# A change to a kernel

A Trainium2 kernel in raw Bass. Each change is traced through the code before it is run; then its result is given, and at the end why.

## The kernel

This version passes the check below. Parts that the changes do not touch are left out, as marked.

~~~python
import itertools
import math
from contextlib import ExitStack, contextmanager
import concourse.bass as bass
from concourse import mybir
ALU = mybir.AluOpType
ACT = mybir.ActivationFunctionType
AX_X = mybir.AxisListType.X
F32 = mybir.dt.float32
F32R = mybir.dt.float32r
F16 = mybir.dt.float16
BF16 = mybir.dt.bfloat16
# ... lines 13 to 20 left out
EXP_LN = "natural_log_exp_and_others"
# ... lines 22 to 50 left out
def wait_item(eng, sem, step, ago=0):
# ... lines 52 to 60 left out
class Kernel:
# ... lines 62 to 70 left out
    def sb(self, name, shape, dt=F32):
        return self.ctx.enter_context(self.nc.sbuf_tensor(name, shape, dt))
    def sem(self, name):
        self.stage_sems.append(self.nc.alloc_semaphore(name))
        return self.stage_sems[-1]
# ... lines 76 to 87 left out
def stage_front(k, ends, x_cols, w, w_turned, atts, x_sb, gat, a_src_rows, log_rows):
    nc, P, T, N, E, H = k.nc, k.P, k.T, k.N, k.E, k.H
    G, R, W, RING, SUMS = k.groups, k.reach, k.span, 40, 3
# ... lines 91 to 95 left out
    K, M = w.shape[0] // 128, w.shape[1]
    CH = M // H
# ... lines 98 to 104 left out
    ROWS = G + 1
# ... lines 106 to 115 left out
    with k.stage("stage_front") as ctx:
        def sb(what, shape, dt=F32):
            return ctx.enter_context(nc.sbuf_tensor(f"{what}_fr", shape, dt))
# ... lines 119 to 122 left out
        x_high = gat.at("x1_high", [128, 2, K, P], F32R, gat.ROWS + 8 * K * M)
# ... lines 124 to 139 left out
        att = sb("att", [CH, 2, H])
# ... lines 141 to 513 left out
def stage_count_all(k):
    nc, P, T, N = k.nc, k.P, k.T, k.N
    name = "count_all"
    R = divisor(k.chunks, 8)
    groups = k.chunks // R
    batches = [(R * b // 3, R * (b + 1) // 3) for b in range(3)]
    with k.stage("stage_count_all") as ctx:
# ... lines 521 to 561 left out
        def _(act):
            act.sem_inc(sums_free, 2)
            def group(t, g):
                done = (t * groups + g) * R
                for b in range(len(batches) + 1):
                    if b < len(batches):
                        lo, hi = batches[b]
                        for r in range(lo, hi):
                            act.activation(distance[:, r], k.node_row[0:P, bass.ds(t * P, P)], ACT.Abs,
                                           bias=k.minus_targets[:, bass.ds(k.pad_left + g * R + r, 1)]).then_inc(distance_done, 1)
# ... lines 572 to 581 left out
            def save(t, slot):
                act.wait_ge(hot_free, (t + 1) * groups * R + R)
                act.copy(k.log_counts[:, t, :], sums(slot, 0, N)).then_inc(sums_free, 1)
# ... lines 585 to 596 left out
def stage_logs(k, log_rows):
    nc, P, T, N = k.nc, k.P, k.T, k.N
    with k.stage("stage_logs") as ctx:
        logs = ctx.enter_context(nc.sbuf_tensor("logs", [P, 2, N], F32))
# ... lines 601 to 617 left out
        def _(sp):
            sp.wait_ge(rows_done, T)
            for t in range(T):
                own = slice(t * P, (t + 1) * P)
                sp.dma_start(log_rows[own, own], plain_diag[:, t]).then_inc(diag_stored, 16)
            sp.wait_ge(diag_stored, 16 * T)
        @block.gpsimd
        def _(pool):
            pool.memset(least[:], LEAST_COUNT).then_inc(least_set, 1)
            pool.sem_inc(tile_done, 2)
            with pool.Fori(0, T // 2) as i:
                for slot in range(2):
                    t = i * 2 + slot
                    pool.wait_ge(tile_done, t + 1)
                    pool.tensor_tensor(loop_counts[:, slot], diag(t), k.ident[0:P, 0:P], ALU.add).then_inc(loops_added, 1)
        @block.scalar
        def _(act):
            act.preload_act_table_set(EXP_LN)
            act.wait_ge(least_set, 1)
            def step(s):
# ... lines 638 to 641 left out
                act.activation(loop_logs[:, s.slot], loop_counts[:, s.slot], ACT.Ln, bias=least[:]).then_inc(logs_ready, 1)
# ... lines 643 to 666 left out
class GatBuffers:
    def __init__(self, k, ctx, hidden):
# ... lines 669 to 675 left out
        places = [nc.sbuf_base + (-nc.sbuf_base) % 32]
        for size in sizes:
            places.append(places[-1] + size)
        ctx.enter_context(nc.sbuf_tensor("gat_room", [128, sum(sizes) // 4], F32))
# ... lines 680 to 692 left out
def stage_gat(k, gat, w2, bias1, atts, bias2, x, a_src_rows, log_rows, turned_w, next_w, next_source):
# ... lines 694 to 699 left out
    K = w2.shape[0] // 128
# ... lines 701 to 703 left out
    A = gat.EARLY
# ... lines 705 to 711 left out
    CH = (gat.hidden // H, w2.shape[1] // H)
    with k.stage("stage_gat") as ctx:
        def sb(what, shape, dt=F32):
            return ctx.enter_context(nc.sbuf_tensor(f"{what}_gat", shape, dt))
# ... lines 716 to 723 left out
        x_high = [gat.at(f"x_high{i}_gat", [128, K, P], F32R, work + i * gat.padded(8 * N) + slot) for i in range(2)]
# ... lines 725 to 744 left out
        max_done, early_exp_done, logs_done, shift_done, added, stats_done, moments_done, spread_done, deviation_done, \
            next_loaded, next_high_done, next_low_done = (
                k.sem(f"{what}_gat") for what in ("max_done", "early_exp_done", "logs_done", "shift_done", "added", "stats_done",
# ... lines 748 to 810 left out
        def _(sp):
# ... lines 812 to 815 left out
            def store_logs(t):
                for a, b in ((0, t * P), ((t + 1) * P, N)):
                    for lo, hi in row_parts(P) if b > a else ():
                        sp.dma_start(log_rows[t * P + lo:t * P + hi, a:b], k.log_counts[lo:hi, t, a:b]).then_inc(logs_stored, 16)
# ... lines 820 to 947 left out
        def _(act):
# ... lines 949 to 953 left out
            def save_turned(u):
# ... lines 955 to 961 left out
                act.copy(probs_t_slot(u).rearrange("p (b c) n -> p b (c n)", c=2), turned(u)).then_inc(probs_saved, 1)
            def save_out(u):
# ... lines 964 to 967 left out
                act.activation(result, out_bank(u), ACT.Copy, scale=inverse[:, column(u)]).then_inc(final_done, 1)
            def copy_out(u):
# ... lines 970 to 973 left out
                act.copy(out_cols[:, pair % 2], cols_bank(pair)).then_inc(out_copied, 1)
# ... lines 975 to 982 left out
            def cut_w(c):
                if c % 2 == 0:
                    act.wait_ge(w_loaded[c // 2], 16)
                act.copy(w_high[:, c], w_rows[:, c]).then_inc(w_high_done, 1)
            def cut_next(c):
                if c == 0:
                    act.wait_ge(next_loaded, 16)
                act.copy(next_w[1][:, c], next_w[0][:, c]).then_inc(next_high_done, 1)
# ... lines 991 to 1015 left out
            def cut_x(t):
                act.wait_ge(y_done, t + 1)
                act.copy(x_high[t % 2][:], y_slots[t % 2][:]).then_inc(x_high_done, 1)
            def save_h(t):
                act.wait_ge(h_summed, t + 1)
                act.copy(h2[:, t], h_bank(t)).then_inc(h_saved, 1)
            def save_src(t):
                act.wait_ge(a_turned, t + 1)
                act.copy(a_src_t[:, own_cols(t)], a_bank(t))
                act.activation(a_low_t[:, own_cols(t)], a_bank(t), ACT.Copy, scale=NEG_SLOPE).then_inc(a_saved, 1)
            def save_spread(j):
# ... lines 1027 to 1029 left out
                act.activation(gat.pair[0:P, 0, 1, a:b], spread_bank(j), ACT.Copy, scale=NEG_SLOPE).then_inc(spread_saved, 1)
# ... lines 1031 to 1082 left out
        def _(dve):
            def ramp(u):
# ... lines 1085 to 1097 left out
                dve.scalar_tensor_tensor(probs[:, u % PROBS], gat.pair[0:P, head % 2, 0], (gat.gap1, gap2)[layer][:, t, head:head + 1],
                                         gat.pair[0:P, head % 2, 1], ALU.add, ALU.max).then_inc(ramp_done, 1)
            def mask(u):
                t = place(u)[2]
                dve.wait_ge(ramp_done, u + 1)
                dve.tensor_tensor_reduce(probs[:, u % PROBS], probs[:, u % PROBS], k.log_counts[:, t],
                                         -1.0, -FLOOR, ALU.add, ALU.min, neg_max[:, column(u)]).then_inc(masked, 1)
            def safe(u):
                dve.wait_ge(exp_done, u + 1)
                dve.tensor_scalar(sums_safe[:, column(u)], sums[:, column(u)], TINY, None, ALU.add).then_inc(sum_safe, 1)
# ... lines 1108 to 1110 left out
            def safe_pair(u):
                both = slice(u % COLUMNS, u % COLUMNS + 2)
                dve.wait_ge(exp_done, u + 2)
                dve.tensor_scalar(sums_safe[:, both], sums[:, both], TINY, None, ALU.add).then_inc(sum_safe, 2)
# ... lines 1115 to 1157 left out
            def shift_early():
# ... lines 1159 to 1161 left out
                dve.tensor_tensor(early_shift[:], early_max[:], early_logs[:], ALU.subtract).then_inc(shift_done, 1)
                dve.wait_ge(shift_done, 1)
# ... lines 1164 to 1169 left out
            def spread_early():
# ... lines 1171 to 1174 left out
                dve.tensor_scalar(early_spread[:], gat.moments[:, :, 1], EPS, None, ALU.add).then_inc(spread_done, 1)
# ... lines 1176 to 1182 left out
            def weigh_atts(t):
# ... lines 1184 to 1188 left out
                for i, (weighed, done) in enumerate(((src_weighed, src_done), (dst_weighed, dst_done))):
                    if t >= 1:
                        dve.wait_ge(done, t)
                    dve.tensor_tensor(h_att[:, i], h2[:, t], att_rows[:, i], ALU.mult).then_inc(weighed, 1)
# ... lines 1193 to 1204 left out
            dve.tensor_scalar(gap2[:], a_all[:, :, 1], 1.0 - NEG_SLOPE, None, ALU.mult).then_inc(gap_done, 1)
            attend(1)
class LayerBuffers:
    def __init__(self, k, ctx, gat, base, hidden):
        nc, P, T, N, D, H = k.nc, k.P, k.T, k.N, k.D, k.H
        C, W, CH = D // 128, 2 * P, D // H
# ... lines 1211 to 1214 left out
        self.k_high, self.k_low = base, base + 4 * C * N
        self.w1 = base + 8 * C * N
        self.wk = gat.HIDDEN
        self.x_high = self.wk + 2 * weight
# ... lines 1219 to 1221 left out
        self.y, self.v_rows = gat.ROWS, gat.ROWS + gat.HALF
# ... lines 1223 to 1231 left out
        ctx.enter_context(nc.sbuf_tensor("layer_room", [128, (self.e + 8 * D - base) // 4], F32))
    def at(self, name, shape, dt, place):
        return self.nc.alloc_sbuf_tensor_at(name, shape, dt, offset=place)
    def halves(self, name, ins, outs, place):
        high = self.at(f"{name}_high", [128, ins, outs], F32R, place)
        low = self.at(f"{name}_low", [128, ins, outs], F32R, place + 4 * ins * outs)
        rows = self.at(f"{name}_rows", [128, ins, outs], F32, place + 4 * ins * outs)
        return rows, high, low
def three_passes(pe, out, x_high, x_low, w_high, w_low, first, last):
    pe.matmul(out, w_high, x_high, start=first, stop=False)
# ... lines 1242 to 1248 stand in the diff
    SCALE = float(CH) ** -0.5
    closing = k.layer == 0
    A = gat.EARLY
    LATE = range(A, T)
    def sb(what, shape, dt=F32):
        return ctx.enter_context(nc.sbuf_tensor(f"{what}_qkv{k.layer}", shape, dt))
    def at(what, shape, dt, place):
        return places.at(f"{what}_qkv{k.layer}", shape, dt, place)
    x_high, x_low = (at(what, [128, 2, C, W], F32R, place) for what, place in (("x_high", places.x_high), ("x_low", places.x_low)))
    q = at("q", [128, C, W], F32, places.q)
    bias, scaled_bias = sb("bias", [128, C]), sb("scaled_bias", [128, C])
    bias_loaded, bias_scaled, high_done, low_done, q_summed, k_summed, v_summed, q_saved, q_high_done, \
        q_low_done, k_high_done, k_low_done, v_saved = (
            k.sem(f"{what}_qkv{k.layer}") for what in ("bias_loaded", "bias_scaled", "high_done", "low_done", "q_summed",
# ... lines 1263 to 1268 stand in the diff
        e = at("e", [P, 2, D], F32, places.e)
        neg_max, sums, shift, logs_of = (sb(what, [P, T]) for what in ("neg_max", "sums", "shift", "logs_of"))
        stats, moments = sb("stats", [P, T - A, 6]), sb("moments", [P, T - A, 2])
        spread, deviation, inverse = (sb(what, [P, T - A]) for what in ("spread", "deviation", "inverse"))
        max_done, exp_done, logs_done, shift_done, added, stats_done, moments_done, spread_done, deviation_done, \
            inverse_done, normed, turned, cols_saved, rows_stored = (
                k.sem(f"{what}_qkv{k.layer}") for what in (
                    "max_done", "exp_done", "logs_done", "shift_done", "added", "stats_done", "moments_done", "spread_done",
# ... lines 1277 to 1292 left out
    def nodes(s):
        return slice(s * W, (s + 1) * W)
    def project_sync(sp):
        for j in range(loaded, 3):
            for c in range(C):
                sp.dma_start(weights[j][0][:, c], sources[j][c * 128:(c + 1) * 128, :]).then_inc(w_loaded[j][c], 16)
            if j == loaded:
                sp.dma_start(bias[:], bq.rearrange("(c p) -> p c", p=128), allow_slow_non_contiguous=True
                             ).then_inc(bias_loaded, 16)
        if loaded == 3:
            sp.dma_start(bias[:], bq.rearrange("(c p) -> p c", p=128), allow_slow_non_contiguous=True
                         ).then_inc(bias_loaded, 16)
        def store_rows(t):
            sp.wait_ge(normed, t + 1)
            for a, b in row_parts(P):
                sp.dma_start(x_rows[t * P + a:t * P + b, :], gat.y[a:b, t, :]).then_inc(rows_stored, 16)
        def load_logs(t):
            for a, b in row_parts(P):
                sp.dma_start(logs[a:b, t], log_rows[t * P + a:t * P + b, :]).then_inc(prefetched, 16)
        if closing:
            for t in range(T):
# ... lines 1314 to 1319 stand in the diff
    def project_tensor(pe):
        def turn(t):
            pe.wait_ge(normed, t + 1)
            if t >= 2:
                pe.wait_ge(cols_saved, t - 1)
            for c in range(C):
                block_t = pe.transpose(turn_bank(t)[:, c * P:(c + 1) * P], gat.y[:, t, c * 128:(c + 1) * 128], k.ident[0:P, 0:P])
            block_t.then_inc(turned, 1)
# ... lines 1328 to 1330 left out
        def by_columns(i, s):
            _, high, low = weights[i]
# ... lines 1333 to 1359 left out
        for s in range(CHUNKS):
            by_columns(0, s)
            if closing and s == 0:
# ... lines 1363 to 1365 left out
            if closing and s == 1:
                turn(4)
                turn(5)
            if closing and s == 2:
# ... lines 1370 to 1373 left out
            if closing and s == 1:
                turn(6)
                turn(7)
        return by_rows
    def project_scalar(act):
        def cut_x(s):
            if s >= 2:
                act.wait_ge(v_summed, s - 1)
# ... lines 1382 to 1389 stand in the diff
            for c in range(C):
                if j >= loaded:
                    act.wait_ge(w_loaded[j][c], 16)
                act.copy(high[:, c], rows[:, c]).then_inc(w_high_done, 1)
        def save_k(s):
            act.wait_ge(k_summed, s + 1)
            act.copy(like_banks(k_high[:, :, nodes(s)]), by_feature(0)).then_inc(k_high_done, 1)
        def save_q(s):
# ... lines 1398 to 1402 left out
            for o in range(C):
                saved = act.activation(q[:, o], product(1, o), ACT.Identity, bias=scaled_bias[:, o:o + 1], scale=SCALE)
            saved.then_inc(q_saved, 1)
            act.wait_ge(q_saved, s + 1)
            act.copy(q_chunks[s][:, 0], q[:]).then_inc(q_high_done, 1)
        def save_last_v(t):
            act.wait_ge(v_summed, CHUNKS + t)
            act.copy(v_rows[:, T - 2 + t, :], v_bank(CHUNKS - 1, t)).then_inc(v_saved, 1)
# ... lines 1411 to 1415 left out
        def save_cols(t):
            act.wait_ge(turned, t + 1)
            act.copy(x[:, :, t * P:(t + 1) * P], turn_bank(t).rearrange("p (c n) -> p c n", n=P)).then_inc(cols_saved, 1)
# ... lines 1419 to 1430 left out
        if closing:
# ... lines 1432 to 1441 left out
            act.preload_act_table_set("sqrt_and_others")
# ... lines 1443 to 1446 left out
            act.preload_act_table_set(EXP_LN)
# ... lines 1448 to 1452 left out
            save_cols(6)
            save_cols(7)
            cut_x(3)
            save_k(2)
            save_q(2)
            save_cols(8)
            save_cols(9)
# ... lines 1460 to 1470 stand in the diff
                if s + 2 < CHUNKS:
                    cut_x(s + 2)
                save_v(s)
        for s in range(CHUNKS - 2, CHUNKS):
            save_k(s)
            save_q(s)
            if s < CHUNKS - 1:
# ... lines 1478 to 1485 stand in the diff
            if s > 0:
                dve.wait_ge(high_done, (s + 1) * C)
                dve.tensor_tensor(x_low[:, s % 2], x[:, :, nodes(s)], x_high[:, s % 2].bitcast(F32), ALU.subtract
                                  ).then_inc(low_done, C)
        def lower_w(j):
            rows, high, low = weights[j]
            for c in range(C):
                dve.wait_ge(w_high_done, (j - ready) * C + c + 1)
                dve.tensor_tensor(low[:, c], rows[:, c], high[:, c].bitcast(F32), ALU.subtract).then_inc(w_low_done, 1)
        def scale_bias():
            dve.wait_ge(bias_loaded, 16)
            dve.tensor_scalar(scaled_bias[:], bias[:], SCALE, None, ALU.mult).then_inc(bias_scaled, 1)
        def cut_k(s):
            dve.wait_ge(k_high_done, s + 1)
            dve.tensor_tensor(like_banks(k_low[:, :, nodes(s)]), by_feature(0), like_banks(k_high[:, :, nodes(s)].bitcast(F32)),
# ... lines 1501 to 1506 left out
        def add(t):
            dve.scalar_tensor_tensor(gat.y[:, t], gat.g[:, t], shift[:, t:t + 1], gat.y[:, t], ALU.add, ALU.add).then_inc(added, 1)
# ... lines 1509 to 1511 left out
        def measure_late():
            dve.wait_ge(logs_done, 1)
            dve.wait_ge(max_done, len(LATE))
            dve.tensor_tensor(shift[:, A:T], neg_max[:, A:T], logs_of[:, A:T], ALU.subtract).then_inc(shift_done, 1)
            dve.wait_ge(shift_done, 1)
# ... lines 1517 to 1525 left out
            dve.tensor_scalar(spread[:], moments[:, :, 1], EPS, None, ALU.add).then_inc(spread_done, 1)
# ... lines 1527 to 1530 left out
        def normalise(t):
            if t < A:
                mean, scale = gat.moments[:, t, 0:1], gat.inverse[:, t:t + 1]
            else:
                mean, scale = moments[:, t - A, 0:1], inverse[:, t - A:t - A + 1]
            dve.tensor_scalar(gat.y[:, t], gat.y[:, t], mean, scale, ALU.subtract, ALU.mult).then_inc(normed, 1)
        if closing:
# ... lines 1538 to 1553 left out
            invert()
            for t in LATE:
                normalise(t)
            cut_k(1)
            lower_x(2)
            cut_q(1)
            lower_x(3)
            cut_k(2)
# ... lines 1562 to 1572 stand in the diff
                lower_x(s + 2)
        for s in range(CHUNKS - 2, CHUNKS):
            cut_k(s)
            cut_q(s)
    return project_sync, project_tensor, project_scalar, project_vector
def attend_parts(k, ctx, places, q_chunks, k_high, k_low, v_rows, logs, log_rows, weights, sources, att, x_rows, ln_b, x_biased):
    nc, P, T, N, D, H = k.nc, k.P, k.T, k.N, k.D, k.H
    CH = D // H
    W = 2 * P
    UNITS, CHUNKS = T * H, T // 2
# ... lines 1583 to 1592 left out
    def sb(what, shape, dt=F32):
        return ctx.enter_context(nc.sbuf_tensor(f"{what}_att{k.layer}", shape, dt))
# ... lines 1595 to 1637 left out
    def attend_sync(sp):
        def load_logs(t):
            sp.wait_ge(masked, (t - KEPT + 1) * H)
            for a, b in row_parts(P):
                sp.dma_start(logs[a:b, t % KEPT], log_rows[t * P + a:t * P + b, :]).then_inc(logs_loaded[t % KEPT], 16)
        def load_x(i):
            for half in range(2):
                cols = slice(half * D // 2, (half + 1) * D // 2)
                sp.wait_ge(x_stored, 32 * (2 * i + half))
                for a, b in row_parts(P):
                    sp.dma_start(x_tile[a:b], x_rows[i * P + a:i * P + b, cols]).then_inc(x_loaded, 16)
                sp.wait_ge(x_added, 2 * i + half + 1)
                for a, b in row_parts(P):
                    sp.dma_start(x_biased[i * P + a:i * P + b, cols], x_tile[a:b]).then_inc(x_stored, 16)
        for r in range(T // 2):
# ... lines 1653 to 1659 left out
            if r == CHUNKS - 1:
                sp.wait_ge(scored, r * PER_CHUNK)
                sp.dma_start(weights[-1][0][:], sources[-1]).then_inc(last_rows_loaded, 16)
# ... lines 1663 to 1669 left out
    def attend_gpsimd(pool):
        if biased:
            pool.wait_ge(bias_loaded, 16)
        for i in range(2 * T if biased else 0):
            cols = slice(i % 2 * D // 2, (i % 2 + 1) * D // 2)
            pool.wait_ge(x_loaded, 32 * (i + 1))
            pool.tensor_tensor(x_tile[:], x_tile[:], bias_rows[:, cols], ALU.add).then_inc(x_added, 1)
# ... lines 1677 to 1739 left out
    def attend_scalar(act, save_last_v):
        def exponential(u):
            act.wait_ge(masked, u + 1)
            act.activation(probs[:, u % SLOTS], probs[:, u % SLOTS], ACT.Exp, scale=-1.0,
                           bias=neg_max[:, column(u)], accum_out=sums[:, column(u)]).then_inc(exp_done, 1)
        def save_turned(u):
            if u >= TURNED:
                act.wait_ge(summed, (u - TURNED) // 2 + 1)
            for j, (lo, hi) in enumerate(CUTS):
                act.wait_ge(piece_turned, u * PIECES + j + 1)
                act.copy(probs_t[:, u % TURNED, lo:hi].rearrange("p c n -> p (c n)"), turned(u, j)).then_inc(piece_saved, 1)
        def save_att(p):
# ... lines 1752 to 1755 left out
            act.copy(att[:, p % PER_TILE, t * P:(t + 1) * P], out_bank(p)).then_inc(att_saved, 1)
        def cut_w(i):
            rows, high, _, a, b = cuts[i]
            if i == 0:
                act.wait_ge(rows_loaded, 16 * (len(weights) - 1))
            if i == len(cuts) - late:
                act.wait_ge(last_rows_loaded, 16)
            act.copy(high[:, a:b], rows[:, a:b]).then_inc(w_high_done, 1)
# ... lines 1764 to 1780 left out
    def attend_vector(dve):
        def mask(u):
# ... lines 1783 to 1790 left out
            dve.tensor_tensor_reduce(probs[:, u % SLOTS], scores(u % 2), logs[:, t % KEPT],
                                     -1.0, -FLOOR, ALU.add, ALU.min, neg_max[:, column(u)]).then_inc(masked, 1)
        def safe(u):
            dve.wait_ge(exp_done, u + 1)
            dve.tensor_scalar(sums_safe[:, column(u)], sums[:, column(u)], TINY, None, ALU.add).then_inc(sum_safe, 1)
# ... lines 1796 to 1814 left out
def stage_project_attend(k, places, projected, attended):
    with k.stage(f"stage_project_attend{k.layer}") as ctx:
        project_sync, project_tensor, project_scalar, project_vector = project_parts(k, ctx, places, *projected)
        attend_sync, attend_tensor, attend_scalar, attend_vector, attend_gpsimd = attend_parts(k, ctx, places, *attended)
# ... lines 1819 to 1825 left out
            attend_tensor(pe, project_tensor(pe))
        @block.scalar
        def _(act):
            attend_scalar(act, project_scalar(act))
        @block.vector
        def _(dve):
            project_vector(dve)
            attend_vector(dve)
# ... lines 1834 to 1841 stand in the diff
    with k.stage("stage_tail") as ctx:
        def sb(what, shape, dt=F32):
            return ctx.enter_context(nc.sbuf_tensor(f"{what}_tl{k.layer}", shape, dt))
        def at(what, shape, dt, place):
            return places.at(f"{what}_tl{k.layer}", shape, dt, place)
        wo, w1, w2 = ((high, low) for _, high, low in weights)
        in_high, in_low = (at(f"in_{half}", [128, 2, C, W], F32R, places.in_high + 8 * C * W * i) for i, half in enumerate(("high", "low")))
        f_place = places.in_high + 16 * C * W
        f = at("f", [128, F, W], F32, f_place + 16 * F * W)
        f_high, f_low = (at(f"f_{half}", [128, 2, F, W], F32R, f_place + 8 * F * W * i) for i, half in enumerate(("high", "low")))
        next_loaded = [k.sem(f"next_loaded{j}_tl{k.layer}") for j in range(len(next_weights))]
# ... lines 1853 to 1858 left out
        scale, shift = k.norm_scale, k.norm_shift
        closing = not next_weights
        if closing:
            k.x1 = at("x1", [P, T, D], F32, places.wq)
# ... lines 1863 to 1875 left out
        def nodes(s):
            return slice(s % CHUNKS * W, (s % CHUNKS + 1) * W)
# ... lines 1878 to 1887 left out
        def _(sp):
            sp.dma_start(bias_o[:], bo.rearrange("(c p) -> p c", p=128), allow_slow_non_contiguous=True).then_inc(bias_loaded, 16)
            for i in range(CHUNKS):
                sp.dma_start(y[:, :, nodes(i)], x_cols.rearrange("(c p) n -> p c n", p=128)[:, :, nodes(i)]).then_inc(x_loaded[i], 16)
# ... lines 1892 to 1899 left out
            if closing:
                sp.dma_start(k.ln_gain[:], ln_g.rearrange("(o d) -> o d", o=1).to_broadcast([128, D])).then_inc(k.ln_gain_loaded, 16)
                for i in range(CHUNKS):
                    for a, b in row_parts(P):
                        sp.dma_start(k.x1[a:b, 2 * i:2 * i + 2],
                                     x_biased.rearrange("(t p) d -> p t d", p=P)[a:b, 2 * i:2 * i + 2]).then_inc(k.x1_loaded[i], 16)
# ... lines 1906 to 1957 left out
        def _(act):
            def cut(s):
# ... lines 1960 to 1968 left out
                for c in range(C if s == 0 else 0):
                    act.copy(in_high[:, 0, c], source[:, c, nodes(0)]).then_inc(high_done, 1)
                if s > 0:
                    act.copy(in_high[:, s % 2], source[:, :, nodes(s)]).then_inc(high_done, C)
            def cut_normed(c):
# ... lines 1974 to 1977 left out
                act.copy(in_high[:, CHUNKS % 2, c], y[:, c, nodes(0)]).then_inc(high_done, 1)
            def begin_second():
                deviate_half(0)
                act.wait_ge(summed, (CHUNKS - 1) * C)
                act.wait_ge(shift_done, 1)
                for c in range(C // 2):
                    act.activation(y[:, c, nodes(0)], y[:, c, nodes(0)], ACT.Identity, bias=shift[:, 0, c:c + 1],
                                   scale=scale[:, 0, c:c + 1]).then_inc(own_normed, 1)
# ... lines 1986 to 1995 left out
            def bend(s):
# ... lines 1997 to 2000 left out
                for c in range(F):
                    saved = act.activation(f[:, c], hidden(s, c), ACT.Relu, bias=bias1[:, c:c + 1])
# ... lines 2003 to 2006 left out
                act.copy(f_high[:, s % 2], f[:]).then_inc(f_high_done, 1)
            def cut_next(c):
                rows, high, _ = next_weights[0]
                if c == 0:
                    act.wait_ge(next_loaded[0], 16)
                act.copy(high[:, c], rows[:, c]).then_inc(next_high_done, 1)
            cut(0)
            cut(1)
            act.preload_act_table_set("sqrt_and_others")
            for s in range(2, CHUNKS):
                cut(s)
            for c in range(C if next_weights else 0):
                cut_next(c)
            begin_second()
            for s in range(CHUNKS, 2 * CHUNKS):
                if s + 1 < 2 * CHUNKS:
# ... lines 2023 to 2032 stand in the diff
            for s in range(CHUNKS + 1, 2 * CHUNKS):
                for c in range(C):
                    if s == CHUNKS + 1 and c == C // 2:
                        pool.wait_ge(shift_done, 2)
                    made = pool.tensor_scalar(y[:, c, nodes(s)], y[:, c, nodes(s)], scale[:, 0, c:c + 1], shift[:, 0, c:c + 1],
                                              ALU.mult, ALU.add)
                made.then_inc(normed, 1)
        @block.vector
        def _(dve):
            def cut(s):
                source = att if s < CHUNKS else y
                for c in range(C if s == 0 else 0):
                    dve.wait_ge(high_done, c + 1)
                    dve.tensor_tensor(in_low[:, 0, c], source[:, c, nodes(0)], in_high[:, 0, c].bitcast(F32), ALU.subtract
                                      ).then_inc(low_done, 1)
                if s > 0:
                    dve.wait_ge(high_done, (s + 1) * C)
                    dve.tensor_tensor(in_low[:, s % 2], source[:, :, nodes(s)], in_high[:, s % 2].bitcast(F32), ALU.subtract
                                      ).then_inc(low_done, C)
            def add(s, c, bias):
# ... lines 2053 to 2056 left out
                dve.scalar_tensor_tensor(cols, result(c), bias[:, c:c + 1], cols, ALU.add, ALU.add).then_inc(added, 1)
            def measure(s, c):
                dve.wait_ge(added, s * C + c + 1)
                dve.bn_stats(stats[:, s // CHUNKS, c, s % CHUNKS, :], y[:, c, nodes(s)]).then_inc(measured, 1)
# ... lines 2061 to 2066 left out
            def lower_normed(c):
                dve.wait_ge(high_done, CHUNKS * C + c + 1)
                dve.tensor_tensor(in_low[:, CHUNKS % 2, c], y[:, c, nodes(0)], in_high[:, CHUNKS % 2, c].bitcast(F32), ALU.subtract
                                  ).then_inc(low_done, 1)
            def spread_half(h):
# ... lines 2072 to 2076 left out
                dve.tensor_scalar(spread[:, 0, half(h)], moments[:, 0, half(h), 1], EPS, None, ALU.add).then_inc(spread_done, 1)
            def shift_half(h):
# ... lines 2079 to 2083 left out
                dve.tensor_tensor(scale[:, 0, half(h)], inverse[:, 0, half(h)], gain[:, 0, half(h)], ALU.mult).then_inc(scale_done, 1)
                dve.wait_ge(scale_done, h + 1)
                dve.tensor_tensor(moved[:, 0, half(h)], moments[:, 0, half(h), 0], scale[:, 0, half(h)], ALU.mult).then_inc(moved_done, 1)
                dve.wait_ge(moved_done, h + 1)
                dve.tensor_tensor(shift[:, 0, half(h)], beta[:, 0, half(h)], moved[:, 0, half(h)], ALU.subtract).then_inc(shift_done, 1)
            def gather_first_norm():
# ... lines 2090 to 2104 left out
                dve.wait_ge(shift_done, 2)
                for c in (2, 3):
                    dve.tensor_scalar(y[:, c, nodes(0)], y[:, c, nodes(0)], scale[:, 0, c:c + 1], shift[:, 0, c:c + 1],
                                      ALU.mult, ALU.add).then_inc(first_normed, 1)
                lower_normed(2)
                lower_normed(3)
            def last_norm():
# ... lines 2112 to 2116 left out
                dve.tensor_scalar(spread[:, 1], moments[:, 1, :, 1], EPS, None, ALU.add).then_inc(spread_done, 1)
# ... lines 2118 to 2120 left out
                dve.tensor_tensor(scale[:, 1], inverse[:, 1], gain[:, 1], ALU.mult).then_inc(scale_done, 1)
                dve.wait_ge(scale_done, 3)
                dve.tensor_tensor(moved[:, 1], moments[:, 1, :, 0], scale[:, 1], ALU.mult).then_inc(moved_done, 1)
                dve.wait_ge(moved_done, 3)
                dve.tensor_tensor(shift[:, 1], beta[:, 1], moved[:, 1], ALU.subtract).then_inc(shift_done, 1)
                dve.wait_ge(shift_done, 3)
# ... lines 2127 to 2136 left out
            for s in range(CHUNKS - 1):
# ... lines 2138 to 2140 left out
                elif next_weights and s == CHUNKS - 2:
# ... lines 2142 to 2144 left out
            for s in range(CHUNKS, 2 * CHUNKS):
                lower_f(s)
                if s + 2 < 2 * CHUNKS:
                    cut(s + 2)
                if s > CHUNKS:
                    gather(s - 1, bias2)
                if next_weights and s < CHUNKS + C - 1:
# ... lines 2152 to 2159 stand in the diff
    W = 2 * P
    GROUPS = T // 2
    RING = 8
    with k.stage("stage_final") as ctx:
        def sb(what, shape, dt=F32):
            return ctx.enter_context(nc.sbuf_tensor(f"{what}_fin", shape, dt))
        z, x1, g = sb("z", [P, T, D]), k.x1, k.ln_gain[0:P]
# ... lines 2167 to 2184 left out
        def nodes(i):
            return slice(i * W, (i + 1) * W)
# ... lines 2187 to 2207 left out
        def _(act):
            def scale_cols(i):
                for c in range(0 if i else C // 2, C):
                    act.activation(cols[:, c, nodes(i)], y[:, c, nodes(i)], ACT.Identity, bias=k.norm_shift[:, 1, c:c + 1],
                                   scale=k.norm_scale[:, 1, c:c + 1]).then_inc(scaled, 1)
# ... lines 2213 to 2233 left out
        def _(dve):
# ... lines 2235 to 2269 left out
            def centres(i):
                invert(1, i)
                dve.wait_ge(inverse_done[1], i + 1)
                dve.scalar_tensor_tensor(centre[:, 2 * i:2 * i + 2], moments[:, 1, 2 * i:2 * i + 2, 0], -1.0,
                                         pair(inverse, 1, i), ALU.mult, ALU.mult).then_inc(centred, 1)
            done = {"stats": 0, "moments": 0}
            for c in range(C // 2):
                dve.tensor_scalar(cols[:, c, nodes(0)], y[:, c, nodes(0)], k.norm_scale[:, 1, c:c + 1],
                                  k.norm_shift[:, 1, c:c + 1], ALU.mult, ALU.add).then_inc(scaled_first, 1)
# ... lines 2279 to 2286 left out
def build(nc, **a):
    src, dst, x = a["src"], a["dst"], a["x"]
    k = Kernel(nc, x, src)
    P, T, N, D, H = k.P, k.T, k.N, k.D, k.H
    with k.ctx:
# ... lines 2292 to 2300 left out
        feature_cols = k.sb("feature_cols", [128, D // 128, N])
# ... lines 2302 to 2305 left out
        log_rows = k.dram("log_rows", [N, N])
        x_rows = k.dram("x_rows", [N, D])
        x_cols = k.dram("x_cols", [D, N])
        x_biased = k.dram("x_biased", [N, D])
        with ExitStack() as gat_ctx:
            gat = GatBuffers(k, gat_ctx, hidden)
            with ExitStack() as edge_ctx:
# ... lines 2313 to 2323 left out
                k.minus_targets = edge_ctx.enter_context(nc.sbuf_tensor("minus_targets", [P, k.chunk_cols], F32))
# ... lines 2325 to 2329 left out
                with nc.If(found < k.E):
# ... lines 2331 to 2334 left out
                    stage_logs(k, log_rows)
            w = {name: a[f"L1_gnn_{name}"] for name in ("Wq", "Wk", "Wv", "Wo", "W1", "W2", "bq", "bo", "b1", "b2",
                                                        "g1", "beta1", "g2", "beta2")}
# ... lines 2338 to 2340 left out
            stage_gat(k, gat, a["L0_gnn_W2"], a["L0_gnn_b1"], (a["L0_gnn_att_src2"], a["L0_gnn_att_dst2"]), a["L0_gnn_b2"],
                      a["x"], a_src_rows, log_rows, feature_place, next_w, w["Wk"][0].rearrange("(c p) o -> p c o", p=128))
        logs_ctx.close()
        C = D // 128
        F = w["b1"].shape[1] // 128
        layers = w["Wq"].shape[0]
        k.norm_scale, k.norm_shift = k.sb("norm_scale", [128, 2, D // 128]), k.sb("norm_shift", [128, 2, D // 128])
        with ExitStack() as ctx:
            places = LayerBuffers(k, ctx, gat, nc.sbuf_base + (-nc.sbuf_base) % 32, F * 128)
            inputs = [[next_w if (layer, name) == (0, "wk") else places.halves(f"{name}{layer}", C, D, place)
                       for name, place in (("wk", places.wk), ("wq", places.wq), ("wv", places.wv))] for layer in range(layers)]
            for layer in range(layers):
                k.layer = layer
                sources = [[w[name][i] for name in ("Wk", "Wq", "Wv")] for i in range(layer, min(layer + 2, layers))]
                k_high, k_low = (places.at(f"k_{half}{layer}", [128, C, N], F32R, place)
                                 for half, place in (("high", places.k_high), ("low", places.k_low)))
                v_rows = places.at(f"v_rows{layer}", [P, T, D], F32, places.v_rows)
                y = places.at(f"logs_or_y{layer}", [128, C, N], F32, places.y)
                logs = y[0:P]
                q_chunks = [places.at(f"q_chunk{i}_{layer}", [128, 2, C, 2 * P], F32R, place) for i, place in enumerate(places.q_chunks)]
                weights = [places.halves(f"{name}{layer}", ins, outs, place) for name, ins, outs, place in (
                    ("wo", C, D, places.wo), ("w1", C, F * 128, places.w1), ("w2", F, D, places.w2))]
# ... lines 2363 to 2374 stand in the diff
    "W1", "att_src1", "att_dst1", "b1", "W2", "att_src2", "att_dst2", "b2")) + tuple(f"L1_gnn_{name}" for name in (
        "Wq", "bq", "Wk", "Wv", "Wo", "bo", "W1", "b1", "W2", "b2", "g1", "beta1", "g2", "beta2", "ln_g", "ln_b"))
TURNED = tuple(f"L1_gnn_{name}" for name in ("Wq", "Wk", "Wv", "Wo", "W1", "W2"))
def kernel(**inputs):
    import numpy as np
    import concourse.bacc as bacc
    from concourse.bass_utils import run_bass_kernel_spmd
    nc = bacc.Bacc("TRN2", target_bir_lowering=False, num_devices=1)
    arrays, args = {}, {}
# ... lines 2384 to 2390 left out
    places = divisor(inputs["x"].shape[0])
    for name, array in (("ends_by_place", np.stack([np.asarray(inputs[v]).reshape(-1, places).T for v in ("src", "dst")], 1)),
# ... lines 2393 to 2403 left out
~~~

## The check

Each version is built for the chip and then run in the instruction-level simulator with its race detector on. The run must end, and the outputs must be finite and agree with the reference within bounds. A version can fail by a data race, a semaphore race, a deadlock, NaN or inf, wrong values, a read of memory that it has not written, or a refusal by the build. The simulator fills memory that was never written with NaN and refuses most reads of bytes that still belong to an earlier tile.

## Change 1, to the kernel above

~~~diff
--- before.py
+++ after.py
@@ -1242,7 +1242,7 @@
     pe.matmul(out, w_high, x_low, start=False, stop=False)
     return pe.matmul(out, w_low, x_high, start=False, stop=last)
 def project_parts(k, ctx, places, x, x_cols, sources, weights, ready, loaded, bq, q_chunks, k_high, k_low, v_rows, logs, log_rows,
-              gat, x_rows):
+              gat, x_rows, last_y):
     nc, P, T, N, D, H = k.nc, k.P, k.T, k.N, k.D, k.H
     C, CH = D // 128, D // H
     W, CHUNKS = 2 * P, T // 2
@@ -1263,6 +1263,7 @@
                                               "k_summed", "v_summed", "q_saved", "q_high_done", "q_low_done",
                                               "k_high_done", "k_low_done", "v_saved"))
     x_stored, prefetched = k.sem(f"x_stored_qkv{k.layer}"), k.sem(f"prefetched_qkv{k.layer}")
+    x_normed = k.sem(f"x_normed_qkv{k.layer}")
     w_loaded = [[k.sem(f"w_loaded{j}_{c}_qkv{k.layer}") for c in range(C)] for j in range(3)]
     w_high_done, w_low_done = k.sem(f"w_high_done_qkv{k.layer}"), k.sem(f"w_low_done_qkv{k.layer}")
     if closing:
@@ -1314,6 +1315,9 @@
                 store_rows(t)
             sp.wait_ge(cols_saved, T)
             sp.wait_ge(rows_stored, 32 * T)
+        else:
+            sp.wait_ge(x_normed, C * CHUNKS)
+            sp.wait_ge(high_done, C)
         for t in range(4):
             load_logs(t)
         sp.dma_start(x_cols.rearrange("(c p) n -> p c n", p=128), x[:]).then_inc(x_stored, 16)
@@ -1382,8 +1386,14 @@
             if closing:
                 act.wait_ge(cols_saved, 2 * s + 2)
             for c in range(C if s == 0 else 0):
-                act.copy(x_high[:, 0, c], x[:, c, nodes(0)]).then_inc(high_done, 1)
+                if closing:
+                    act.copy(x_high[:, 0, c], x[:, c, nodes(0)]).then_inc(high_done, 1)
+                else:
+                    act.activation(x_high[:, 0, c], last_y[:, c, nodes(0)], ACT.Identity, bias=k.norm_shift[:, 1, c:c + 1],
+                                   scale=k.norm_scale[:, 1, c:c + 1]).then_inc(high_done, 1)
             if s > 0:
+                if not closing:
+                    act.wait_ge(x_normed, (s + 1) * C)
                 act.copy(x_high[:, s % 2], x[:, :, nodes(s)]).then_inc(high_done, C)
         def cut_w(j):
             rows, high, _ = weights[j]
@@ -1460,11 +1470,11 @@
             cut_x(4)
             save_v(2)
         else:
-            act.preload_act_table_set(EXP_LN)
             cut_x(0)
             for j in range(ready, 3):
                 cut_w(j)
             cut_x(1)
+            act.preload_act_table_set(EXP_LN)
             for s in range(CHUNKS - 2):
                 save_k(s)
                 save_q(s)
@@ -1478,8 +1488,14 @@
                 save_v(s)
         return save_last_v
     def project_vector(dve):
+        def norm_x(s):
+            for c in range(C):
+                dve.tensor_scalar(x[:, c, nodes(s)], last_y[:, c, nodes(s)], k.norm_scale[:, 1, c:c + 1],
+                                  k.norm_shift[:, 1, c:c + 1], ALU.mult, ALU.add).then_inc(x_normed, 1)
         def lower_x(s):
             for c in range(C if s == 0 else 0):
+                if not closing:
+                    dve.wait_ge(x_normed, c + 1)
                 dve.wait_ge(high_done, c + 1)
                 dve.tensor_tensor(x_low[:, 0, c], x[:, c, nodes(0)], x_high[:, 0, c].bitcast(F32), ALU.subtract
                                   ).then_inc(low_done, 1)
@@ -1562,11 +1578,15 @@
             cut_q(2)
             lower_x(4)
         else:
+            norm_x(0)
             lower_x(0)
+            norm_x(1)
             scale_bias()
             for j in range(ready, 3):
                 lower_w(j)
             lower_x(1)
+            for s in range(2, CHUNKS):
+                norm_x(s)
             for s in range(CHUNKS - 2):
                 cut_k(s)
                 cut_q(s)
@@ -1834,8 +1854,7 @@
         @block.gpsimd
         def _(pool):
             attend_gpsimd(pool)
-def stage_tail(k, places, att, x_cols, weights, bo, b1, b2, norms, y, out, next_weights, next_sources, x_biased,
-               ln_g):
+def stage_tail(k, places, att, x_cols, weights, bo, b1, b2, norms, y, next_weights, next_sources, x_biased, ln_g):
     nc, P, T, N, D = k.nc, k.P, k.T, k.N, k.D
     C, F = D // 128, b1.shape[0] // 128
     W, CHUNKS = 2 * P, T // 2
@@ -2023,10 +2042,6 @@
                     cut(s + 1)
                 bend(s)
             deviate_last()
-            if not closing:
-                act.wait_ge(shift_done, 3)
-            for c in range(C // 2, 0 if closing else C):
-                act.activation(out[:, c], y[:, c], ACT.Identity, bias=shift[:, 1, c:c + 1], scale=scale[:, 1, c:c + 1])
         @block.gpsimd
         def _(pool):
             pool.wait_ge(shift_done, 1)
@@ -2152,8 +2167,6 @@
                     lower_next(s - CHUNKS + 1)
             gather(2 * CHUNKS - 1, bias2)
             last_norm()
-            for c in range(0 if closing else C // 2):
-                dve.tensor_scalar(out[:, c], y[:, c], scale[:, 1, c:c + 1], shift[:, 1, c:c + 1], ALU.mult, ALU.add)
 def stage_final(k, cols, y, out):
     nc, P, T, N, D = k.nc, k.P, k.T, k.N, k.D
     C = D // 128
@@ -2363,12 +2376,12 @@
                 stage_project_attend(
                     k, places,
                     (feature_cols, x_cols, sources[0], inputs[layer], 1, 3 if layer else 1, w["bq"][layer], q_chunks,
-                     k_high, k_low, v_rows, logs, log_rows, gat, x_rows),
+                     k_high, k_low, v_rows, logs, log_rows, gat, x_rows, y),
                     (q_chunks, k_high, k_low, v_rows, logs, log_rows, weights,
                      [w[name][layer].rearrange("(c p) o -> p c o", p=128) for name in ("Wo", "W1", "W2")],
                      feature_cols, x_rows, a["L1_gnn_ln_b"], x_biased))
                 stage_tail(k, places, feature_cols, x_cols, weights, w["bo"][layer], w["b1"][layer], w["b2"][layer],
-                           ((w["g1"][layer], w["beta1"][layer]), (w["g2"][layer], w["beta2"][layer])), y, feature_cols,
+                           ((w["g1"][layer], w["beta1"][layer]), (w["g2"][layer], w["beta2"][layer])), y,
                            inputs[layer + 1] if layer + 1 < layers else (), sources[-1], x_biased, a["L1_gnn_ln_g"])
         stage_final(k, feature_cols, y, a["out"])
 INPUTS = ("x", "src", "dst") + tuple(f"L0_gnn_{name}" for name in (
~~~

### Trace

1. The diff, hunk by hunk.
- `project_parts` gains the argument `last_y`.
- New semaphore `x_normed`.
- `project_sync`, non-closing branch: waits `x_normed >= C * CHUNKS` and `high_done >= C` before `load_logs` and the `x_cols` store.
- `cut_x`, non-closing: chunk 0 becomes an Identity activation from `last_y` into `x_high` (F32R); later chunks wait on `x_normed >= (s + 1) * C`.
- `preload_act_table_set(EXP_LN)` moves behind `cut_x(1)`.
- New `norm_x(s)` on VectorE writes `x` from `last_y`; `lower_x(0)` waits on `x_normed`.
- Vector order: `norm_x(0)`, `lower_x(0)`, `norm_x(1)`, and `norm_x(2..)` after `lower_x(1)`.
- `stage_tail` loses `out`, and the ScalarE and VectorE blocks that wrote `out` from `y`.
- `build` passes `y` as `last_y` and drops `feature_cols` from the tail call.

2. Sizes. The closing branch runs `save_cols(9)`, `cut_x(4)` and `lower_x(4)`, which points to T = 10 and CHUNKS = 5. `for c in (2, 3)` beside `range(C // 2)` gives C = 4. In `project_parts`, `closing = k.layer == 0`, so the new code runs for layer 1 and later; the non-closing tail branch being removed implies at least two layers.

3. `x_normed` counts. `norm_x(s)` adds 1 per c, so it reaches 4 after chunk 0, 8 after chunk 1, and 20 after chunk 4. `lower_x(0)` waits for 1 to 4, `cut_x(1)` for 8, `cut_x(2)` for 12, `cut_x(4)` for 20, and the sync queue for `C * CHUNKS` = 20. One engine increments it, and the Trainium skill, "PSUM — Partial Sum Buffer", gives VectorE a strict FIFO queue, so each value names one instruction. All thresholds match.

4. Can the engines wait on each other in a cycle? VectorE runs `norm_x(0)` with no wait. `lower_x(0)` needs `high_done` 1 to 4, which `cut_x(0)` gives with no wait. `norm_x(1)` follows, then `scale_bias` needs `bias_loaded`. That DMA is issued under `if loaded == 3`, ahead of the new sync waits, so it is not blocked. `lower_w` needs `w_high_done` from `cut_w`, which precedes `cut_x(1)` and waits on no load when `loaded` is 3. `lower_x(1)` needs `high_done >= 8` from `cut_x(1)`, which needs `x_normed >= 8`, already issued. `norm_x(2..4)` precede `cut_k(0)`, so `cut_x(2)` on ScalarE is fed before VectorE waits on `save_k(0)`. The sync queue's waits at 20 and 4 are met without any load that it still holds. No cycle forms.

5. Reads of `x` after the new writes. `lower_x(0)` reads `x[:, c, nodes(0)]` behind `dve.wait_ge(x_normed, c + 1)`. `lower_x(s)` for s > 0 waits on `high_done >= (s + 1) * C`, raised by a `cut_x(s)` that itself waited on `x_normed >= (s + 1) * C`, so the order is carried through ScalarE. The store `x_cols <- x[:]` sits behind the wait at 20. The earlier readers of `feature_cols` (as `att` in the tail) belong to the previous stage; the body of `k.stage` is left out. `save_att` later writes `feature_cols` after attention output, which depends on all `k_low` chunks and so on `lower_x(4)`, hence after `norm_x(4)`.

6. Overwrite of `last_y` by `load_logs`. `logs = y[0:P]` shares the bytes. The readers of `last_y` are 20 VectorE instructions and four ScalarE activations. `sp.wait_ge(x_normed, C * CHUNKS)` covers the first group. `sp.wait_ge(high_done, C)` covers the second, since the first four increments of `high_done` are those activations. The write-after-read is closed by these two lines.

7. Removed blocks. The ScalarE block took `act.wait_ge(shift_done, 3)` with it; it guarded only the removed activations. The VectorE block relied on `dve.wait_ge(shift_done, 3)` in `last_norm`, which stays. `k.norm_scale[:, 1]` and `k.norm_shift[:, 1]` are now read one stage later. They come from `k.sb` outside the layer loop, so the name is the same in both stages, and `last_norm` writes them before the stage ends.

8. Operand legality and values. The new activation reads F32 SBUF with `[128, 1]` pointer scale and bias, and writes F32R as the former `act.copy` did. The Trainium skill, "ScalarE: Activation LUTs", says identity is a filler function in every table set, so the later preload does not leave it missing. ScalarE computes scale and bias in one rounding, while `norm_x` multiplies and then adds. `x_low = x - x_high` is formed from the written `x_high`, so high plus low still follows `x`. No value fault appears here.

9. Which tensor is `last_y`? Inside the loop, `y = places.at(f"logs_or_y{layer}", [128, C, N], F32, places.y)` makes a new tensor on each trip, and the call passes that `y`. For layer 0 the tail writes `logs_or_y0` through the `x_cols` load, `add` and the norms. For layer 1, `y` is `logs_or_y1`, made by `alloc_sbuf_tensor_at` at the same offset `places.y`. The address agrees, but the name differs from the one that holds the data.

10. Who writes `logs_or_y1` before its first read? Its first writer is `load_logs(0)` through `logs`, and step 6 shows that this DMA is now held until all 24 readers have finished. The tail of layer 1 writes it only in the following stage. The first instructions of the layer 1 stage are `norm_x(0)`, reading `last_y[:, 0, nodes(0)]`, and `cut_x(0)`, reading the same slice, neither behind a wait. At that moment those bytes were last written as `logs_or_y0`. In the version before the change every read of `y` came after a write under the same layer's name: `logs` by `load_logs`, the tail's `y` by its own load, and `stage_final` using the last trip's `y`. `inputs` is built once before the loop, so weights loaded in one tail are read under the same names in the next stage. The new reads are through a name that has written nothing, on bytes that still belong to the earlier tensor, which the check states the simulator refuses.

11. Weighing. Semaphore counts, the wait graph, the overwrite by `load_logs` and the operand types all close on quoted lines. Layer 0 takes the unchanged closing path, and its shortened tail loses only the final writes. The one fault is the read of `logs_or_y1` at the start of layer 1's projection; it happens on every schedule, and before any other new access of that stage can matter. The remaining doubt is whether the simulator tracks ownership between tensors placed by `at` at one offset; if it went by address only, the values would be right. The forecast is a refused read of bytes that still hold `logs_or_y0`.

Verdict before the run: it reads memory that it has not written, or goes out of bounds (chance of passing: 17 in 100).

### Result

The version read memory that it had not written, or went out of bounds.

~~~text
RuntimeError: Attempt to read data for sbuf tensor logs_or_y1_16953 (id: 176) accessed memory that's potentially conflicting with
  - logs_or_y0_10452 (line 1234, 
~~~

## Trying a fix

Steps 9 and 10 found it: the read names `logs_or_y1_16953` (id 176); the bytes are `logs_or_y0_10452`'s, whose line 1234 is the allocation in `at`. The message is cut there. `build` must pass the previous trip's `y`, saved before rebinding.

~~~diff
--- before.py
+++ after.py
@@ -2369,4 +2369,5 @@
                                  for half, place in (("high", places.k_high), ("low", places.k_low)))
                 v_rows = places.at(f"v_rows{layer}", [P, T, D], F32, places.v_rows)
+                last_y = y if layer else None
                 y = places.at(f"logs_or_y{layer}", [128, C, N], F32, places.y)
                 logs = y[0:P]
@@ -2377,5 +2378,5 @@
                     k, places,
                     (feature_cols, x_cols, sources[0], inputs[layer], 1, 3 if layer else 1, w["bq"][layer], q_chunks,
-                     k_high, k_low, v_rows, logs, log_rows, gat, x_rows, y),
+                     k_high, k_low, v_rows, logs, log_rows, gat, x_rows, last_y),
                     (q_chunks, k_high, k_low, v_rows, logs, log_rows, weights,
                      [w[name][layer].rearrange("(c p) o -> p c o", p=128) for name in ("Wo", "W1", "W2")],
~~~

Layer 1 now reads `logs_or_y0`, the tensor that layer 0's tail wrote; layer 0 gets None, which its closing branch never touches. No space or count changes. `load_logs` writes the bytes as `logs_or_y1` only after `x_normed` reaches 20 and `high_done` 4, so all 24 reads come first. The remaining risk is a fault hidden behind the refused read, likely around the later `x_cols` store, whose waiters are left out. A pass is expected. Chance of passing: 85 in 100.

The patched version passed the check.

The run confirms that reading through the earlier trip's tensor satisfies the check; the patched version was not run on a chip. The patch changes which handle the new reads use, and nothing else: both tensors have offset `places.y`, shape and dtype alike, so the same bytes are read with the same waits. It quiets the check and gives up no part of the change. `stage_final` already takes the last trip's `y`.

## Why change 1 failed

The rule comes from the check and the message: most reads through one tensor are refused while their bytes belong to another, even at one offset. The `places.at` line also stands in the passing kernel. There the printed reads of `y` and `logs` follow a load under the same layer's name, which protected them.

Both names have the same shape, dtype and offset, so a chip would read the same bytes and only the checker objects (not run).

The trace in hindsight. Step 10 decided it, on the naming found in step 9. Recounted with C = 4 and CHUNKS = 5, the `x_normed` thresholds are 1 to 4 for `lower_x(0)`, 8, 12, 16 and 20 for `cut_x(1)` to `cut_x(4)`, and 20 for the sync queue, and `last_y` has 20 + 4 = 24 readers. Step 2 inferred these sizes, since the lines that set D and T are left out. Steps 5 and 7 rested on the left-out body of `k.stage`, and step 4 on left-out TensorE waits. The message settles the doubt of step 11: the simulator tracks ownership between tensors placed by `at` at one offset. The patched version differs from the failing one only in `build` and passed the check, so its unchanged waits held in the simulator.

To carry over. When a change moves a read past the point where another tensor is placed over the same bytes, as here where `alloc_sbuf_tensor_at` makes the buffer again on each loop trip, check which handle is passed. The simulator refuses most reads that do not go through the tensor that last wrote those bytes.
